# A change to a kernel

A Trainium2 kernel in raw Bass. Each change is traced through the code before it is run; then its result is given, and at the end why.

## The reference

~~~python
import numpy as np
import jax
import jax.numpy as jnp
def _softmax(x, axis=-1):
    return jax.nn.softmax(x, axis=axis)
def _gelu(x):
    return jax.nn.gelu(x, approximate=True)
def _silu(x):
    return jax.nn.silu(x)
def _sigmoid(x):
    return jax.nn.sigmoid(x)
def _layernorm(x, axis=-1, eps=1e-05):
    m = jnp.mean(x, axis=axis, keepdims=True)
    v = jnp.var(x, axis=axis, keepdims=True)
    return (x - m) / jnp.sqrt(v + eps)
def _scatter_add(tgt, idx, src, axis=0):
    return tgt.at[idx].add(src)
def _segment_sum(src, seg, n):
    return jax.ops.segment_sum(src, seg, n)
kernel_name = 'mk_sandwich_d1_jaxref_r8_dda21e'
def setup_inputs(seed: int=0):
    np.random.seed(seed)
    _w = jnp.asarray
    def _L0_attn_setup():
        import jax, jax.numpy as jnp
        import numpy as np
        B, S, D, H = (4, 256, 128, 16)
        HEAD = D // H
        DENOM = float(np.sqrt(D))
        def _split_heads(x):
            b, s, _ = x.shape
            return x.reshape(b, s, H, HEAD).transpose(0, 2, 1, 3)
        key = jax.random.key(seed)
        ks = jax.random.split(key, 5)
        scale = 1.0 / np.sqrt(D)
        return {'hidden_state': jax.random.normal(ks[0], (B, S, D), dtype=jnp.float32), 'attention_mask': jnp.ones((B, S), dtype=jnp.int32), 'w_q': jax.random.normal(ks[1], (D, D), dtype=jnp.float32) * scale, 'w_k': jax.random.normal(ks[2], (D, D), dtype=jnp.float32) * scale, 'w_v': jax.random.normal(ks[3], (D, D), dtype=jnp.float32) * scale, 'w_o': jax.random.normal(ks[4], (D, D), dtype=jnp.float32) * scale}
    _L0_attn_in = _L0_attn_setup()
    def _L0_ffn_setup():
        import jax, jax.numpy as jnp
        import numpy as np
        HIDDEN = 128
        INTER = 512
        NUM_EXPERTS = 8
        TOP_K = 2
        EPS = 1e-05
        def _layer_norm(x, g, b):
            m = jnp.mean(x, axis=-1, keepdims=True)
            v = jnp.mean(jnp.square(x - m), axis=-1, keepdims=True)
            return (x - m) * jax.lax.rsqrt(v + EPS) * g + b
        key = jax.random.key(seed)
        ks = jax.random.split(key, 8)
        s = 0.02
        return {'x': jax.random.normal(ks[0], (4, 256, HIDDEN), dtype=jnp.float32), 'ln1_g': jnp.ones((HIDDEN,), jnp.float32), 'ln1_b': jnp.zeros((HIDDEN,), jnp.float32), 'attn_w': jax.random.normal(ks[1], (HIDDEN, HIDDEN), jnp.float32) * s, 'ln2_g': jnp.ones((HIDDEN,), jnp.float32), 'ln2_b': jnp.zeros((HIDDEN,), jnp.float32), 'gate_w': jax.random.normal(ks[2], (NUM_EXPERTS, HIDDEN), jnp.float32) * s, 'gate_proj': jax.random.normal(ks[3], (NUM_EXPERTS, INTER, HIDDEN), jnp.float32) * s, 'up_proj': jax.random.normal(ks[4], (NUM_EXPERTS, INTER, HIDDEN), jnp.float32) * s, 'down_proj': jax.random.normal(ks[5], (NUM_EXPERTS, HIDDEN, INTER), jnp.float32) * s}
    _L0_ffn_in = _L0_ffn_setup()
    _d = {'L0_attn_hidden_state': _L0_attn_in['hidden_state'], 'L0_attn_attention_mask': _L0_attn_in['attention_mask'], 'L0_attn_w_q': _L0_attn_in['w_q'], 'L0_attn_w_k': _L0_attn_in['w_k'], 'L0_attn_w_v': _L0_attn_in['w_v'], 'L0_attn_w_o': _L0_attn_in['w_o'], 'L0_ffn_ln1_g': _L0_ffn_in['ln1_g'], 'L0_ffn_ln1_b': _L0_ffn_in['ln1_b'], 'L0_ffn_attn_w': _L0_ffn_in['attn_w'], 'L0_ffn_ln2_g': _L0_ffn_in['ln2_g'], 'L0_ffn_ln2_b': _L0_ffn_in['ln2_b'], 'L0_ffn_gate_w': _L0_ffn_in['gate_w'], 'L0_ffn_gate_proj': _L0_ffn_in['gate_proj'], 'L0_ffn_up_proj': _L0_ffn_in['up_proj'], 'L0_ffn_down_proj': _L0_ffn_in['down_proj']}
    _x0 = _d['L0_attn_hidden_state']
    _d['L0_attn_hidden_state'] = jax.random.normal(jax.random.fold_in(jax.random.key(seed), 1), (8, 256, 128), dtype=_x0.dtype)
    del _x0
    return _d
def reference(L0_attn_hidden_state, L0_attn_attention_mask, L0_attn_w_q, L0_attn_w_k, L0_attn_w_v, L0_attn_w_o, L0_ffn_ln1_g, L0_ffn_ln1_b, L0_ffn_attn_w, L0_ffn_ln2_g, L0_ffn_ln2_b, L0_ffn_gate_w, L0_ffn_gate_proj, L0_ffn_up_proj, L0_ffn_down_proj):
    def _L0_attn_ref(hidden_state, attention_mask, w_q, w_k, w_v, w_o):
        import jax, jax.numpy as jnp
        import numpy as np
        B, S, D, H = (4, 256, 128, 16)
        HEAD = D // H
        DENOM = float(np.sqrt(D))
        def _split_heads(x):
            b, s, _ = x.shape
            return x.reshape(b, s, H, HEAD).transpose(0, 2, 1, 3)
        q = _split_heads(hidden_state @ w_q.T)
        k = _split_heads(hidden_state @ w_k.T)
        v = _split_heads(hidden_state @ w_v.T)
        qk = jnp.einsum('bhqd,bhkd->bhqk', q, k) / DENOM
        attn = jax.nn.softmax(qk, axis=-1)
        ctx = jnp.einsum('bhqk,bhkd->bhqd', attn, v)
        ctx = ctx.transpose(0, 2, 1, 3).reshape(hidden_state.shape[0], hidden_state.shape[1], D)
        return ctx @ w_o.T
    def _L0_ffn_ref(x, ln1_g, ln1_b, attn_w, ln2_g, ln2_b, gate_w, gate_proj, up_proj, down_proj):
        import jax, jax.numpy as jnp
        import numpy as np
        HIDDEN = 128
        INTER = 512
        NUM_EXPERTS = 8
        TOP_K = 2
        EPS = 1e-05
        def _layer_norm(x, g, b):
            m = jnp.mean(x, axis=-1, keepdims=True)
            v = jnp.mean(jnp.square(x - m), axis=-1, keepdims=True)
            return (x - m) * jax.lax.rsqrt(v + EPS) * g + b
        B, S, H = x.shape
        h = x + jnp.einsum('bsh,oh->bso', _layer_norm(x, ln1_g, ln1_b), attn_w)
        t = _layer_norm(h, ln2_g, ln2_b).reshape(-1, H)
        T = t.shape[0]
        logits = jnp.einsum('th,eh->te', t, gate_w)
        top_vals, top_idx = jax.lax.top_k(logits, TOP_K)
        rw = jax.nn.softmax(top_vals, axis=-1)
        comb = jnp.zeros((T, NUM_EXPERTS), dtype=t.dtype)
        comb = comb.at[jnp.arange(T)[:, None], top_idx].add(rw)
        out = jnp.zeros_like(t)
        for e in range(NUM_EXPERTS):
            g = jnp.einsum('th,ih->ti', t, gate_proj[e])
            u = jnp.einsum('th,ih->ti', t, up_proj[e])
            oe = jnp.einsum('ti,hi->th', jax.nn.silu(g) * u, down_proj[e])
            out = out + comb[:, e:e + 1] * oe
        return h + out.reshape(B, S, H)
    x = L0_attn_hidden_state
    x = x + _layernorm(_L0_attn_ref(_layernorm(x, axis=-1), L0_attn_attention_mask, L0_attn_w_q, L0_attn_w_k, L0_attn_w_v, L0_attn_w_o), axis=-1)
    x = x + _layernorm(_L0_ffn_ref(_layernorm(x, axis=-1), L0_ffn_ln1_g, L0_ffn_ln1_b, L0_ffn_attn_w, L0_ffn_ln2_g, L0_ffn_ln2_b, L0_ffn_gate_w, L0_ffn_gate_proj, L0_ffn_up_proj, L0_ffn_down_proj), axis=-1)
    return x
_drawn_inputs = setup_inputs
def setup_inputs(seed=0):
    import zlib
    import numpy as np
    out = dict(_drawn_inputs(seed))
    spreads = {'L0_ffn_ln1_g': (1.0, 0.6),
     'L0_ffn_ln1_b': (0.0, 0.8),
     'L0_ffn_ln2_g': (1.0, 0.6),
     'L0_ffn_ln2_b': (0.0, 0.8)}
    factors = {'L0_ffn_gate_w': 8.0,
     'L0_ffn_gate_proj': 8.0,
     'L0_ffn_up_proj': 8.0,
     'L0_ffn_down_proj': 8.0}
    for name, (base, spread) in spreads.items():
        noise = np.random.default_rng([zlib.crc32(name.encode()), seed]).standard_normal(out[name].shape)
        drawn = base * np.exp(spread * noise) if base else spread * noise
        out[name] = jnp.asarray(drawn.astype(out[name].dtype))
    for name, factor in factors.items():
        out[name] = (out[name] * factor).astype(out[name].dtype)
    return out
~~~

## The kernel

This version passes the check below. Parts that the changes do not touch are left out, as marked.

~~~python
from contextlib import ExitStack
import concourse.bass as bass
from concourse import mybir
P = 128
F32 = mybir.dt.float32
BF16 = mybir.dt.bfloat16
U32 = mybir.dt.uint32
I32 = mybir.dt.int32
ALU = mybir.AluOpType
ACT = mybir.ActivationFunctionType
AX = mybir.AxisListType
# ... lines 12 to 17 stand in the diff
EXPERTS = 8
TOP = 2
LAG = 2
RING = 4
ROW = 132
C_IDENT, C_UPPER, C_ONES, C_IOTA, C_REGION, C_DEST = 0, 128, 256, 384, 400, 416
C_LOWER, C_STEP, C_TILE, C_PAD, C_SHARE, C_END = 424, 488, 504, 544, 676, 684
class Batch:
    def __init__(self, n, parity, pair):
        self.n, self.parity, self.pair = n, parity, pair
    def plus(self, d):
        p = self.parity + d
        return Batch(self.n + d, p % 2, self.pair + p // 2)
def fixed(n):
    return Batch(n, n % 2, n // 2)
class Tile:
    def __init__(self, n, slot, round_):
        self.n, self.slot, self.parity, self.round = n, slot, slot % 2, round_
    def plus(self, d):
        s = self.slot + d
        return Tile(self.n + d, s % RING, self.round + s // RING)
def fixed_tile(n):
    return Tile(n, n % RING, n // RING)
def block_kernel(nc, x, wqk, wv, wo, attn_w, gate_w, norms, gate_up, down, consts, out):
    NB, S, D = x.shape
    QT = S // P
    NT = NB * QT
    TOKENS = NB * S
    INTER = down.shape[1] // EXPERTS
# ... lines 47 to 50 left out
    SCALE = 1.0 / float(D) ** 0.5
# ... lines 52 to 56 left out
    ys = nc.dram_tensor("routed_results", [TOP * TOKENS, D], F32, kind="Internal").ap()
    ctx = ExitStack()
    with ctx:
        def sb(name, shape, dt=F32):
            return ctx.enter_context(nc.sbuf_tensor(name, shape, dt))
        def bank(name):
            return ctx.enter_context(nc.psum_tensor(name, [P, 512], F32))
        def sem(name):
            return ctx.enter_context(nc.semaphore(name))
# ... lines 66 to 72 left out
        neg_half = sb("neg_half", [P, NT])
# ... lines 74 to 84 left out
        x2_sb = sb("x2_sb", [P, NT, D])
        h_sb = sb("h_sb", [P, NT, D])
# ... lines 87 to 95 left out
        stacks = sb("stacks", [P, 2, 2, HEADS, S], BF16)
        q_stack, k_stack = stacks[:, 0], stacks[:, 1]
# ... lines 98 to 134 left out
        before = sb("before", [P, 2, EXPERTS], BF16)
# ... lines 136 to 139 left out
        slot = sb("slot", [P, 2, TOP * QT], U32)
        gate_up_sb = sb("gate_up_sb", [P, EXPERTS * 2 * INTER])
        down_sb = sb("down_sb", [P, EXPERTS * INTER])
# ... lines 143 to 156 left out
        rows_in = sb("rows_in", [P, RING, ROW])
# ... lines 158 to 160 left out
        hidT = sb("hidT", [P, 2, INTER])
        dest = sb("dest", [P, RING], U32)
        weight = sb("weight", [P, RING])
        res = sb("res", [P, RING, D])
        room = stacks[:, :, :, :, :].rearrange("p w a h s -> p (w a h s)").bitcast(F32)
# ... lines 166 to 177 stand in the diff
        s_cst, s_wqk, s_wvo, s_wffn = sem("consts_in"), sem("wqk_in"), sem("small_weights_in"), sem("ffn_weights_in")
        s_xin = [sem("x_in_0"), sem("x_in_1"), sem("x_in_rest")]
        s_const_b, s_stack_ones, s_vzero, s_rows0 = sem("bf16_consts"), sem("stack_ones"), sem("v_ones"), sem("rows_cleared")
        s_xst, s_xmv, s_xve, s_xr = sem("x_stats"), sem("x_mean_var"), sem("x_var_eps"), sem("x_rstd")
        s_half = sem("exponents_ready")
        s_xnb, s_xnow, s_ynb, s_znb, s_hnb = sem("x_bias"), sem("x_scales_at_hand"), sem("y_bias"), sem("z_bias"), sem("h_bias")
        s_xn, s_xnT_ps, s_xnT = sem("x_normed"), sem("xT_in_psum"), sem("xT_in_sbuf")
        s_qk_ps, s_hi, s_rest, s_mid, s_lo = sem("qk_in_psum"), sem("high_part"), sem("rest_after_high"), sem("middle_part"), sem("low_part")
        s_parts = [sem("parts_in_dram_0"), sem("parts_in_dram_1")]
        s_stack = [[sem(f"stack_in_{p}{f}") for f in range(2)] for p in range(2)]
        s_v_ps, s_v = sem("v_in_psum"), sem("v_in_sbuf")
        s_smax_ps, s_smax = sem("max_scores_in_psum"), sem("max_found")
        s_sh_hi, s_sh, s_shT_ps, s_shT = sem("shift_high"), sem("shift_low"), sem("shiftT_in_psum"), sem("shiftT_in_sbuf")
        s_shin = [sem("shift_rows_in_0"), sem("shift_rows_in_1")]
        s_sexp_ps, s_exp, s_pv = sem("exp_scores_in_psum"), sem("probs_ready"), sem("pv_group_done")
        s_u = sem("pv_bank_copied")
        s_uT, s_den, s_ctx = sem("ctx_tile_in_psum"), sem("denominators_inverted"), sem("ctx_tile_ready")
        s_ctxT_ps, s_ctxT, s_y_ps, s_y = sem("ctxT_in_psum"), sem("ctxT_in_sbuf"), sem("y_in_psum"), sem("y_in_sbuf")
        s_yst, s_ymv, s_yve, s_yr, s_yn, s_x2 = sem("y_stats"), sem("y_mean_var"), sem("y_var_eps"), sem("y_rstd"), sem("y_normed"), sem("x2_ready")
        s_zst, s_zmv, s_zve, s_zr, s_z, s_zn = sem("x2_stats"), sem("x2_mean_var"), sem("x2_var_eps"), sem("x2_rstd"), sem("z_ready"), sem("z_normed")
        s_znT_ps, s_znT, s_aw_ps, s_h = sem("znT_in_psum"), sem("znT_in_sbuf"), sem("attn_w_in_psum"), sem("h_ready")
        s_hst, s_hmv, s_hve, s_hr, s_hn = sem("h_stats"), sem("h_mean_var"), sem("h_var_eps"), sem("h_rstd"), sem("h_normed")
        s_tT_ps, s_tT, s_lg_ps, s_lg = sem("tT_in_psum"), sem("tT_in_sbuf"), sem("logits_in_psum"), sem("logits_in_sbuf")
        s_top, s_idx, s_oh, s_chb, s_inb, s_bef = sem("top_values"), sem("top_indices"), sem("one_hots"), sem("chosen_bf16"), sem("batch_counted"), sem("counts_before")
        s_gap, s_gape, s_gaps, s_w0, s_w1 = sem("logit_gap"), sem("gap_exp"), sem("gap_sum"), sem("weight_0"), sem("weight_1")
        s_pl_ps, s_pl, s_slot = sem("places_in_psum"), sem("chosen_places_in_sbuf"), sem("slots_ready")
        s_hn2, s_dst = sem("rows_copied"), sem("destinations_written")
        s_scat = [sem("rows_scattered_0"), sem("rows_scattered_1")]
        s_cnt_ps, s_tab = sem("counts_in_psum"), sem("table_step")
        s_pad = sem("padding_written")
        s_rin = [sem(f"rows_in_{i}") for i in range(RING)]
        s_wn, s_rT_ps, s_rT = sem("expert_weights_placed"), sem("rowsT_in_psum"), sem("rowsT_in_sbuf")
# ... lines 210 to 222 stand in the diff
            return SCATTER * (b.pair + 1) + 16 * b.parity
        def wait(eng, s, value, own=False):
            if not isinstance(value, int) or value > 0:
                eng.wait_ge(s, value)
                if own and not isinstance(value, int):
                    eng.nop(nofuse=True)
        def pipeline(eng, step):
            step(fixed(-1), a=True, m=True, e=False, c=False, d=False, first=True)
            step(fixed(0), a=True, m=True, e=True, c=False, d=False)
            step(fixed(1), a=True, m=True, e=True, c=True, d=False)
            with eng.Fori(0, (NB - 4) // 2) as i:
                step(Batch(i * 2 + 2, 0, i + 1), a=True, m=True, e=True, c=True, d=True)
                step(Batch(i * 2 + 3, 1, i + 1), a=True, m=True, e=True, c=True, d=True)
            step(fixed(NB - 2), a=False, m=True, e=True, c=True, d=True)
            step(fixed(NB - 1), a=False, m=False, e=True, c=True, d=True)
            step(fixed(NB), a=False, m=False, e=False, c=True, d=True)
            step(fixed(NB + 1), a=False, m=False, e=False, c=False, d=True)
        def max_turn(s, m, e, h):
            if h < LAG:
                return (s, HEADS - LAG + h) if e else None
            return (s.plus(1), h - LAG) if m else None
        def tiles(eng, body):
            for n in range(RING):
                body(fixed_tile(n), first=n == 0)
            with eng.Fori(1, TILES // RING - 1) as i:
                for slot in range(RING):
# ... lines 249 to 258 stand in the diff
        def _(sp):
            sp.dma_start(x_sb[:, 0:QT, :], x[0].rearrange("(t p) d -> p t d", p=P)).then_inc(s_xin[0], 16)
            sp.dma_start(cst[:, :], consts).then_inc(s_cst, 16)
            sp.dma_start(wqk_sb[:, :, :], wqk).then_inc(s_wqk, 16)
            sp.dma_start(x_sb[:, QT:2 * QT, :], x[1].rearrange("(t p) d -> p t d", p=P)).then_inc(s_xin[1], 16)
            sp.dma_start(wv_sb[:, :], wv).then_inc(s_wvo, 16)
            sp.dma_start(wo_sb[:, :], wo).then_inc(s_wvo, 16)
            sp.dma_start(attn_w_sb[:, :], attn_w).then_inc(s_wvo, 16)
            sp.dma_start(gate_w_sb[:, :], gate_w).then_inc(s_wvo, 16)
            sp.dma_start(norms_sb[:, :], norms).then_inc(s_wvo, 16)
            sp.dma_start(x_sb[:, 2 * QT:NT, :], x[2:NB].rearrange("b (t p) d -> p (b t) d", p=P)).then_inc(s_xin[2], 16)
            def send_parts(b):
                wait(sp, s_lo, b.n + 1, own=True)
                for f in range(2):
                    sp.dma_start(parts_dram[b.parity, f].rearrange("w i c t -> c (w i) t"),
                                 parts[64 * f:64 * f + 64, b.parity].rearrange("c w i t -> c (w i) t")).then_inc(s_parts[f], 16)
            def stack(b, f, between=lambda: None):
                wait(sp, s_parts[f], 16 * (b.n + 1), own=True)
                wait(sp, s_sexp_ps, (b.n - 2) * HEADS + HD * f + HD, own=True)
                k_parts = parts_dram[b.parity, f, 1].rearrange("i (d s) t -> (i d) (s t)", s=HD)
                sp.dma_start(k_stack[0:STACK, b.parity, HD * f:HD * f + HD, :],
                             k_parts.unsqueeze(0).to_broadcast([PARTS, PARTS * HD, HD * S])).then_inc(s_stack[b.parity][f], 16)
                for i in range(PARTS):
# ... lines 282 to 284 left out
                    sp.dma_start(q_stack[24 * i:24 * i + 24, b.parity, HD * f:HD * f + HD, :],
                                 q_part.unsqueeze(0).to_broadcast([PARTS, HD, HD * S])).then_inc(s_stack[b.parity][f], 16)
            def shift_rows(b, f):
                wait(sp, s_shT, 2 * b.n + f + 1, own=True)
                sp.dma_start(q_stack[STACK:STACK + SHIFT_ROWS, b.parity, HD * f:HD * f + HD, :], shiftT[:, f, :]
                             ).then_inc(s_shin[f], 16)
            def step(s, a, m, e, c, d, first=False):
                if first:
                    for b in (s.plus(1), s.plus(2)):
# ... lines 294 to 304 stand in the diff
                elif m:
# ... lines 306 to 313 stand in the diff
                row = sp.value_load(pad_at[0:1, e_:e_ + 1], min_val=0, max_val=EXPERTS * REGION - P)
                sp.dma_start(xs[bass.ds(row, P), :], cst[:, C_PAD:C_PAD + ROW]).then_inc(s_pad, 16)
            sp.wait_ge(s_pad, 16 * EXPERTS)
            for p in range(2):
                sp.wait_ge(s_scat[p], scattered(fixed(NB - 2 + p)))
            def load_rows(t, first=False, last=False):
                row = sp.value_load(table[0:1, 0, at(t.n)], min_val=0, max_val=EXPERTS * REGION)
                wait(sp, s_rT_ps, t.n - RING + 1, own=True)
                wait(sp, s_aux, t.n - RING + 1, own=True)
                sp.dma_start(rows_in[:, t.slot, :], xs[bass.ds(row, P), :]).then_inc(s_rin[t.slot], 16)
# ... lines 324 to 344 stand in the diff
            def shift_T(b, f, before_this):
                pe.wait_ge(s_sh, 2 * b.n + f + 1)
                before_this()
                for t in range(QT):
# ... lines 349 to 367 left out
            def max_scores(b, h):
                if h % 8 == 0:
                    pe.wait_ge(s_stack[b.parity][h // 8], 16 * 4 * (b.pair + 1))
# ... lines 371 to 429 left out
            def step(s, a, m, e, c, d, first=False):
                A, M, C, D_ = s.plus(2), s.plus(1), s.plus(-1), s.plus(-2)
                nothing = lambda: None
                if first:
                    x_T(M, nothing)
                    project_qk(M)
                    x_T(A, lambda: wait(pe, s_rest, M.n + 1))
                    project_qk(A)
                for h in range(HEADS):
# ... lines 439 to 449 left out
                    if h == 2 and a and e:
                        x_T(A, lambda: wait(pe, s_shT, 2 * s.n + 1))
                    if h == 3 and e:
                        shift_T(s, 1, (lambda: wait(pe, s_xnT, A.n + 1)) if a else (lambda: wait(pe, s_shT, 2 * s.n + 1)))
                    if h == 2 and d:
                        if not m:
                            wait(pe, s_pl, D_.n)
# ... lines 457 to 471 left out
                    if h == 9 and m:
                        project_v(M, (lambda: wait(pe, s_rest, A.n + 1)) if a else (lambda: wait(pe, s_shT, 2 * s.n + 2)))
                    if h == 9 and e:
                        pv(s, 1)
                    if h == 9 and d:
                        h_T(D_)
                    if h == 11 and m:
                        shift_T(M, 0, lambda: wait(pe, s_v, M.n + 1))
                    if h == 11 and d:
                        two_tiles(D_, ps_d, s_tT, D_.n + 1, tT, gate_w_sb[:, :], EXPERTS, s_lg_ps)
                    if h == 13 and e:
                        pv(s, 2)
                    if h == 15 and d:
                        wait(pe, s_lg, D_.n + 1)
                        places(D_)
            pe.wait_ge(s_cst, 16)
            pe.wait_ge(s_const_b, 3)
            pe.wait_ge(s_wqk, 16)
            pe.wait_ge(s_wvo, 16 * 5)
            pipeline(pe, step)
            pe.wait_ge(s_bef, NB + 1)
# ... lines 493 to 499 stand in the diff
                wait(pe, s_rT, t.n - 1)
                nc.tensor.transpose(ps_rT[p][:, 0:P], rows_in[:, t.slot, 0:P], ident).then_inc(s_rT_ps, 1)
            def gate_and_up(t):
                p = t.parity
# ... lines 504 to 512 left out
            def down_product(t):
                p = t.parity
                col = pe.value_load(table[0:1, 2, at(t.n)], min_val=0, max_val=(EXPERTS - 1) * INTER)
# ... lines 516 to 533 left out
        def _(act):
# ... lines 535 to 543 left out
            def normed(src, dst, r, nb, done):
                for t in range(QT):
                    nc.scalar.activation(dst(t), src(t), ACT.Identity, bias=nb(t), scale=r(t)).then_inc(done, 1)
# ... lines 547 to 568 left out
            def exps(b, h):
# ... lines 570 to 573 left out
                nc.scalar.activation(probs[:, h % 8, :, :].rearrange("p t s -> p (t s)"), ps_exp[h % 2][:, :], ACT.Exp,
                                     scale=SCALE).then_inc(s_exp, 1)
# ... lines 576 to 586 left out
            def affine(b, ready, dst, done, k):
                wait(act, ready, b.n + 1)
                nc.scalar.activation(dst, ps_d[:, 0:S], ACT.Identity, bias=norms_sb[:, k + 1:k + 2],
                                     scale=norms_sb[:, k:k + 1]).then_inc(done, 1)
# ... lines 591 to 593 left out
            def step(s, a, m, e, c, d, first=False):
                A, M, C, D_ = s.plus(2), s.plus(1), s.plus(-1), s.plus(-2)
# ... lines 596 to 606 left out
                for h in range(HEADS):
# ... lines 608 to 637 left out
                    if h == 14 and d:
                        gap_exp(D_)
            act.wait_ge(s_half, 1)
            nc.scalar.activation(table_loaded[:, :], neg_half[:, 0:1], ACT.Exp)
            pipeline(act, step)
            def row_T(t):
                wait(act, s_rT_ps, t.n + 1)
                wait(act, s_up, t.n - 1)
                nc.scalar.activation(rT[:, t.parity, :], ps_rT[t.parity][:, 0:P], ACT.Identity, bias=norms_sb[:, 3:4],
                                     scale=norms_sb[:, 2:3]).then_inc(s_rT, 1)
            def silu_of(t, first=False, last=False):
                if first:
                    row_T(t)
                if not last:
                    row_T(t.plus(1))
                wait(act, s_gate, t.n + 1)
# ... lines 654 to 664 stand in the diff
                for t in range(QT):
                    nc.vector.bn_stats(st[:, t, :], src(t)).then_inc(s_st, 1)
                wait(dve, s_st, 2 * b.n + 2, own=True)
                for t in range(QT):
                    nc.vector.bn_aggr(mv[:, t, :], st[:, t, :]).then_inc(s_mv, 1)
            def x_stats(first, last):
                for t in range(first, last):
                    nc.vector.bn_stats(x_st[:, t, :], x_sb[:, t, :]).then_inc(s_xst, 1)
                dve.wait_ge(s_xst, last)
                for t in range(first, last):
                    nc.vector.bn_aggr(x_mv[:, t, :], x_st[:, t, :]).then_inc(s_xmv, 1)
            def x_scales(b):
                dve.wait_ge(s_xnb, min(b.n + 1, 3) if isinstance(b.n, int) else 3)
                nc.vector.tensor_copy(x_now[:, b.parity], x_rn[:, :, tiles_of(b)]).then_inc(s_xnow, 1)
# ... lines 679 to 713 left out
            def h_out(b):
                wait(dve, s_aw_ps, b.n + 1)
                nc.vector.tensor_tensor(h_sb[:, tiles_of(b), :], ps_d[:, 0:S].rearrange("p (t d) -> p t d", t=QT), z[:, :, :],
                                        ALU.add).then_inc(s_h, 1)
                wait(dve, s_h, b.n + 1, own=True)
# ... lines 719 to 721 left out
            def top_two(b):
                wait(dve, s_lg, b.n + 1, own=True)
                for t in range(QT):
                    nc.vector.max(top8[:, t, :], logits[:, t, :]).then_inc(s_top, 1)
                wait(dve, s_top, 2 * b.n + 2, own=True)
# ... lines 727 to 729 left out
            def one_hots(b):
                wait(dve, s_idx, 2 * b.n + 2)
                nc.vector.tensor_tensor(chosen[:, :, :, :], iota8.unsqueeze(1).to_broadcast([P, TOP, QT, EXPERTS]),
                                        idx8[:, :, 0:TOP].rearrange("p t k -> p k t").unsqueeze(3).to_broadcast([P, TOP, QT, EXPERTS]),
                                        ALU.is_equal).then_inc(s_oh, 1)
            def both_choices(b):
                wait(dve, s_oh, b.n + 1)
                nc.vector.tensor_tensor(chosen_b[:, b.parity], chosen[:, 0], chosen[:, 1], ALU.add).then_inc(s_chb, 1)
            def slots_and_counts(b):
                wait(dve, s_pl_ps, b.n + 1)
                nc.vector.tensor_tensor(place_c[:, :, :], chosen[:, :, :, :].rearrange("p c t e -> p c (t e)"),
                                        ps_d[:, 0:16].unsqueeze(1).to_broadcast([P, TOP, 16]), ALU.mult).then_inc(s_pl, 1)
                wait(dve, s_chb, b.n + 1)
                nc.vector.tensor_tensor(in_batch[:, :], chosen_b[:, b.parity, 0, :], chosen_b[:, b.parity, 1, :], ALU.add).then_inc(s_inb, 1)
                wait(dve, s_pl, b.n + 1)
                with nc.allow_low_precision(reason="the sum is a whole number below 2 ** 24"):
                    nc.vector.tensor_reduce(slot[:, b.parity, :], place_c[:, :, :].rearrange("p c (t e) -> p (c t) e", e=EXPERTS),
                                            AX.X, ALU.add).then_inc(s_slot, 1)
                wait(dve, s_inb, b.n + 1)
                nc.vector.tensor_tensor(before[:, 1 - b.parity, :], before[:, b.parity, :], in_batch[:, :], ALU.add).then_inc(s_bef, 1)
# ... lines 750 to 757 stand in the diff
                    x_stats(2 * QT, NT)
                for h in range(HEADS):
                    if h == 0 and a and not first:
                        x_scales(A)
# ... lines 762 to 768 left out
                    if h == 0 and d:
                        zn_of(D_)
# ... lines 771 to 776 left out
                    if h == 4 and d:
                        wait(dve, s_z, 2 * D_.n + 2)
# ... lines 779 to 785 left out
                    if h == 9 and c:
                        wait(dve, s_y, C.n + 1, own=True)
# ... lines 788 to 794 left out
                    if h == 12 and d:
                        top_two(D_)
                    if h == 12 and d:
                        one_hots(D_)
                    if h == 13 and d:
                        both_choices(D_)
                    if h == 13 and c:
                        wait(dve, s_x2, C.n + 1, own=True)
                        stats(C, lambda t: x2_sb[:, tile_at(C, t), :], z_st, z_mv, s_zst, s_zmv)
                    if h == 15 and d:
                        slots_and_counts(D_)
            dve.wait_ge(s_cst, 16)
            nc.vector.tensor_copy(ident_b[:, :], ident).then_inc(s_const_b, 1)
            nc.vector.tensor_copy(upper_b[:, :], cst[:, C_UPPER:C_UPPER + P]).then_inc(s_const_b, 1)
            nc.vector.tensor_copy(ones_b[:, :], cst[:, C_ONES:C_ONES + P]).then_inc(s_const_b, 1)
            nc.vector.tensor_copy(before[:, 0, :], cst[:, C_SHARE:C_END]).then_inc(s_bef, 1)
            dve.wait_ge(s_bef, 1)
# ... lines 812 to 818 stand in the diff
                steps[0] += 1
                instruction.then_inc(s_tab, 1)
                dve.wait_ge(s_tab, steps[0])
            def row_of(column, n):
                return cst[:, column:column + n]
# ... lines 824 to 828 left out
            link(nc.vector.tensor_reduce(n_tiles[:, :], tile_gt[:, :, :], AX.X, ALU.add))
            link(nc.vector.tensor_tensor(tile_lo[:, :, :], n_tiles[:, :].unsqueeze(1).to_broadcast([P, EXPERTS, EXPERTS]), tri, ALU.mult))
            link(nc.vector.tensor_reduce(tile_end[:, :], tile_lo[:, :, :], AX.X, ALU.add))
# ... lines 832 to 835 left out
            link(nc.vector.tensor_reduce(tile_e[:, :], past[:, :, :], AX.X, ALU.add))
            link(nc.vector.tensor_reduce(tile_s[:, :], past_n[:, :, :], AX.X, ALU.add))
            link(nc.vector.tensor_tensor(tile_row[:, 0, :], row_of(C_TILE, TILES), tile_s[:, :], ALU.subtract))
            link(nc.vector.tensor_scalar(tile_w[:, 1, :], tile_e[:, :], EXPERTS - 0.5, float(P), ALU.is_lt, ALU.mult))
            link(nc.vector.tensor_tensor(tile_row[:, 1, :], tile_row[:, 0, :], tile_w[:, 1, :], ALU.mult))
            link(nc.vector.scalar_tensor_tensor(table[:, 0, :], tile_e[:, :], float(REGION), tile_row[:, 1, :], ALU.mult, ALU.add))
            link(nc.vector.tensor_scalar(table[:, 1, :], tile_e[:, :], float(EXPERTS - 1), float(2 * INTER), ALU.min, ALU.mult))
# ... lines 843 to 849 stand in the diff
                wait(dve, s_ysc[p], t.round * 16)
                nc.vector.tensor_copy(dest[:, p:p + 1], rows_in[:, p, P + 1:P + 2])
                nc.vector.tensor_copy(weight[:, p:p + 1], rows_in[:, p, P:P + 1]).then_inc(s_aux, 1)
            def hidden(t):
# ... lines 854 to 858 left out
            def result(t):
                p = t.slot
# ... lines 861 to 863 left out
            def place_weights(t):
                col = dve.value_load(table[0:1, 1, at(t.n)], min_val=0, max_val=(EXPERTS - 1) * 2 * INTER)
                wait(dve, s_up, t.n - 1)
                nc.vector.tensor_copy(w_now[:, t.parity, :], gate_up_sb[:, bass.ds(col, 2 * INTER)]).then_inc(s_wn, 1)
            def tile_elementwise(t, first=False, last=False):
                if first:
                    place_weights(t)
                if not last:
                    place_weights(t.plus(1))
                aux(t)
                hidden(t)
                if not first:
                    result(t.plus(-1))
# ... lines 877 to 895 stand in the diff
                wait(pool, s_mv, 2 * b.n + 2, own=True)
                nc.gpsimd.tensor_scalar(ve[:, :], mv[:, :, 1], EPS, None, ALU.add).then_inc(s_ve, 1)
                nc.gpsimd.tensor_scalar(nm[:, :], mv[:, :, 0], -1.0, None, ALU.mult).then_inc(s_ve, 1)
                wait(pool, s_ve, 2 * b.n + 2, own=True)
                nc.gpsimd.tensor_tensor(r[:, :], ve[:, :], neg_half[:, 0:QT], ALU.pow).then_inc(s_r, 1)
                wait(pool, s_r, b.n + 1, own=True)
                nc.gpsimd.tensor_tensor(nb[:, :], nm[:, :], r[:, :], ALU.mult).then_inc(s_nb, 1)
            def low_part(b):
                wait(pool, s_mid, b.n + 1, own=True)
                nc.gpsimd.tensor_tensor(parts[:, b.parity, :, 2, :], rest1[:, :, :], parts[:, b.parity, :, 1, :],
                                        ALU.subtract).then_inc(s_lo, 1)
            def x_rstd(first, last, count):
                pool.wait_ge(s_xmv, last)
                nc.gpsimd.tensor_scalar(x_ve[:, first:last], x_mv[:, first:last, 1], EPS, None, ALU.add).then_inc(s_xve, 1)
                nc.gpsimd.tensor_scalar(neg_mean[:, first:last], x_mv[:, first:last, 0], -1.0, None, ALU.mult).then_inc(s_xve, 1)
                pool.wait_ge(s_xve, 2 * count)
                nc.gpsimd.tensor_tensor(x_rn[:, 0, first:last], x_ve[:, first:last], neg_half[:, 0:last - first], ALU.pow).then_inc(s_xr, 1)
# ... lines 913 to 915 left out
            def x2(b):
                wait(pool, s_yn, 2 * b.n + 2, own=True)
                nc.gpsimd.tensor_tensor(x2_sb[:, tiles_of(b), :], yn[:, :, :], x_sb[:, tiles_of(b), :], ALU.add).then_inc(s_x2, 1)
            def z_rstd(b):
                wait(pool, s_zmv, 2 * b.n + 2, own=True)
                nc.gpsimd.tensor_scalar(z_ve[:, 0, :], z_mv[:, :, 1], EPS, None, ALU.add).then_inc(s_zve, 1)
                nc.gpsimd.tensor_scalar(z_ve[:, 1, :], z_mv[:, :, 1], 1.0 + EPS, EPS * EPS, ALU.mult, ALU.add).then_inc(s_zve, 1)
                nc.gpsimd.tensor_scalar(neg_mean_z[:, :], z_mv[:, :, 0], -1.0, None, ALU.mult).then_inc(s_zve, 1)
                wait(pool, s_zve, 3 * b.n + 3, own=True)
                nc.gpsimd.tensor_tensor(z_r[:, :, :].rearrange("p a t -> p (a t)"), z_ve[:, :, :].rearrange("p a t -> p (a t)"),
                                        neg_half[:, 0:2 * QT], ALU.pow).then_inc(s_zr, 1)
                wait(pool, s_zr, b.n + 1, own=True)
                nc.gpsimd.tensor_tensor(z_nb[:, :], neg_mean_z[:, :], z_r[:, 0, :], ALU.mult).then_inc(s_znb, 1)
            def copy_rows(b):
                wait(pool, s_hn, 2 * b.n + 2, own=True)
                nc.gpsimd.tensor_scalar(rows[:, b.parity, :, 1, 0:P], rows[:, b.parity, :, 0, 0:P], 1.0, 0.0, ALU.mult, ALU.add).then_inc(s_hn2, 1)
                at = rows[:, b.parity, :, :, P + 1]
                nc.gpsimd.tensor_scalar(at, at, float(2 * S), None, ALU.add).then_inc(s_dst, 1)
            def weights(b):
                wait(pool, s_gape, b.n + 1, own=True)
                nc.gpsimd.tensor_scalar(gap_s[:, :], gap_e[:, :], 1.0, None, ALU.add).then_inc(s_gaps, 1)
                wait(pool, s_gaps, b.n + 1, own=True)
                nc.gpsimd.tensor_tensor(rows[:, b.parity, :, 0, P], gap_s[:, :], neg_one[:, :], ALU.pow).then_inc(s_w0, 1)
                wait(pool, s_w0, b.n + 1, own=True)
                nc.gpsimd.tensor_tensor(rows[:, b.parity, :, 1, P], gap_e[:, :], rows[:, b.parity, :, 0, P], ALU.mult).then_inc(s_w1, 1)
            def scatter(b):
                wait(pool, s_hn2, b.n + 1, own=True)
                wait(pool, s_dst, b.n + 1, own=True)
                wait(pool, s_w1, b.n + 1, own=True)
                wait(pool, s_slot, b.n + 1, own=True)
# ... lines 946 to 952 left out
            def step(s, a, m, e, c, d, first=False):
                C, D_ = s.plus(-1), s.plus(-2)
                if first:
                    low_part(s.plus(1))
                    low_part(s.plus(2))
# ... lines 958 to 963 left out
                    pool.wait_ge(s_cst, 16)
                    nc.gpsimd.tensor_copy(rows[:, :, :, :, P + 1], cst[:, C_DEST:C_DEST + 8].rearrange("p (a t c) -> p a t c", a=2, t=QT)
                                          ).then_inc(s_rows0, 1)
                    pool.wait_ge(s_rows0, 2)
# ... lines 968 to 974 stand in the diff
                if a and e:
                    low_part(s.plus(2))
                if d:
                    copy_rows(D_)
# ... lines 979 to 982 left out
                if d:
                    weights(D_)
                    scatter(D_)
            nc.gpsimd.memset(neg_half[:, :], -0.5).then_inc(s_half, 1)
# ... lines 987 to 989 left out
            nc.gpsimd.memset(stacks[:, 0].rearrange("p a h s -> p (a h s)").bitcast(F32), 0.0).then_inc(s_stack_ones, 1)
            pipeline(pool, step)
            pool.wait_ge(s_tab, TABLE_STEPS)
            def scatter_results(t):
                p = t.slot
                wait(pool, s_res, t.n + 1, own=True)
                nc.gpsimd.indirect_dma_start(
                    out=ys[:, :], out_offset=bass.IndirectOffsetOnAxis(ap=dest[:, p:p + 1], axis=0),
                    in_=res[:, p, :], in_offset=None,
                    bounds_check=TOP * TOKENS - 1, oob_is_err=False).then_inc(s_ysc[p], 16)
            def tile_moves(t, first=False, last=False):
                if not first:
                    scatter_results(t.plus(-1))
# ... lines 1003 to 1027 stand in the diff
    c[:, C_UPPER:C_UPPER + P] = np.triu(np.ones((P, P)), 1)
    c[:, C_ONES:C_ONES + P] = 1.0
    c[:, C_IOTA:C_IOTA + 16] = np.tile(np.arange(EXPERTS), 2)
    c[:, C_REGION:C_REGION + 16] = np.tile(np.arange(EXPERTS) * region, 2)
    for parity in range(2):
        for t in range(2):
            for k in range(TOP):
# ... lines 1035 to 1039 left out
    c[:, C_PAD + P + 1] = TOP * tokens
    return c
def layouts(np, v):
# ... lines 1043 to 1048 left out
    gate_up = np.stack([gate, up], axis=2).reshape(d, -1)
    down = v["L0_ffn_down_proj"].transpose(0, 2, 1)
    down = down.reshape(EXPERTS, -1, P, d).transpose(2, 0, 1, 3).reshape(P, -1)
# ... lines 1052 to 1073 left out
~~~

## The check

Each version is built for the chip and then run in the instruction-level simulator with its race detector on. The run must end, and the outputs must be finite and agree with the reference within bounds. A version can fail by a data race, a semaphore race, a deadlock, NaN or inf, wrong values, a read of memory that it has not written, or a refusal by the build. The simulator fills memory that was never written with NaN and refuses most reads of bytes that still belong to an earlier tile. The race detector takes semaphore waits and drains, with what follows from them, as order. Queue order serves between TensorE's matmuls and transposes, except in the row-tile case below; on another engine it does not order a compute instruction's write after an earlier compute instruction's read, whatever the distance. It also counts as data races, when nothing orders them, two engines on one PSUM bank and 32-partition quadrant, reads included; two matmuls from different row tiles of one tiling mode into one bank and quadrant; and two Pool instructions in which different Q7 cores both read or both write the same 16 partitions, the cores being counted from each operand's start partition. A wait on an engine's compute instruction covers its earlier compute instructions. Most reads of SBUF or PSUM bytes last written under another tensor's name are refused, padding included.

## Change 1, to the kernel above

~~~diff
--- before.py
+++ after.py
@@ -12,6 +12,7 @@
 EPS = 1e-5
 HEADS = 16
 HD = 8
+TWO_ONES = 1.0019378662109375
 PARTS = 3
 STACK = PARTS * PARTS * HD
 SHIFT_ROWS = 2
@@ -166,12 +167,12 @@
         ya = room[:, 0:TOP * NT * D].rearrange("p (c t d) -> p c t d", c=TOP, d=D)
         o1 = on = room[:, TOP * NT * D:(TOP + 1) * NT * D].rearrange("p (t d) -> p t d", d=D)
         o2 = x3 = room[:, (TOP + 1) * NT * D:(TOP + 2) * NT * D].rearrange("p (t d) -> p t d", d=D)
-        o_st = sb("o_st", [P, RING, QT, 6])
-        o_mv = sb("o_mv", [P, RING, QT, 2])
-        o_ve = sb("o_ve", [P, RING, QT])
-        neg_mean_o = sb("neg_mean_o", [P, RING, QT])
-        o_r = sb("o_r", [P, RING, QT])
-        o_nb = sb("o_nb", [P, RING, QT])
+        o_st = sb("o_st", [P, 2, 2 * QT, 6])
+        o_mv = sb("o_mv", [P, 2, 2 * QT, 2])
+        o_ve = sb("o_ve", [P, 2, 2 * QT])
+        neg_mean_o = sb("neg_mean_o", [P, 2, 2 * QT])
+        o_r = sb("o_r", [P, 2, 2 * QT])
+        o_nb = sb("o_nb", [P, 2, 2 * QT])
         ps = [bank(f"ps{i}") for i in range(8)]
         ps_max, ps_exp, ps_pv, ps_a, ps_c, ps_d = ps[0:2], ps[2:4], ps[4], ps[5], ps[6], ps[7]
         ps_gate, ps_up, ps_rT, ps_res = ps[0:2], ps[2:4], ps[4:6], ps[6:8]
@@ -210,13 +211,16 @@
         s_gate, s_up, s_silu, s_hid = sem("gate_in_psum"), sem("up_in_psum"), sem("silu_ready"), sem("hidden_ready")
         s_res_ps, s_aux, s_res = sem("result_in_psum"), sem("weight_and_destination"), sem("result_ready")
         s_ysc = [sem(f"results_scattered_{i}") for i in range(RING)]
-        s_ya = [sem(f"results_in_{i}") for i in range(RING)]
+        s_ya = [sem("results_in_0"), sem("results_in_1")]
         s_o1, s_o2, s_ost, s_omv, s_ove, s_or, s_on, s_x3 = (sem("h_plus_first"), sem("ffn_out"), sem("ffn_stats"), sem("ffn_mean_var"),
                                                             sem("ffn_var_eps"), sem("ffn_rstd"), sem("ffn_normed"), sem("x3_ready"))
         s_onb, s_out = sem("ffn_bias"), sem("out_written")
         block = ctx.enter_context(nc.Block())
         def tiles_of(b):
             return at(b.n * QT, QT)
+        UT = 2 * QT
+        def unit(u):
+            return at(u.n * UT, UT)
         def tile_at(b, t):
             return at(b.n * QT + t)
         def scattered(b):
@@ -249,10 +253,10 @@
                     body(Tile(i * RING + slot, slot, i))
             for n in range(TILES - RING, TILES):
                 body(fixed_tile(n), last=n == TILES - 1)
-        def batches(eng, body):
-            with eng.Fori(0, NB // RING) as i:
-                for slot in range(RING):
-                    body(Tile(i * RING + slot, slot, i))
+        def units(eng, body):
+            with eng.Fori(0, NB // 4) as i:
+                for slot in range(2):
+                    body(Tile(i * 2 + slot, slot, i))
         def at(n, k=1):
             return slice(n, n + k) if isinstance(n, int) else bass.ds(n, k)
         @block.sync
@@ -294,11 +298,14 @@
                         send_parts(b)
                         stack(b, 0)
                         stack(b, 1)
-                    sp.dma_start(down_sb[:, :], down).then_inc(s_wffn, 16)
                     shift_rows(s.plus(1), 0)
                     return
                 if e:
                     shift_rows(s, 1)
+                    for w_sb, w in ((gate_up_sb, gate_up), (down_sb, down)):
+                        share = w.shape[1] // NB
+                        cols = slice(s.n * share, s.n * share + share) if isinstance(s.n, int) else bass.ds(s.n * share, share)
+                        sp.dma_start(w_sb[:, cols], w[:, cols]).then_inc(s_wffn, 16)
                 if a:
                     send_parts(s.plus(2))
                     stack(s.plus(2), 0, between=lambda: shift_rows(s.plus(1), 0))
@@ -306,8 +313,7 @@
                     shift_rows(s.plus(1), 0)
                 if a:
                     stack(s.plus(2), 1)
-            sp.dma_start(gate_up_sb[:, :], gate_up).then_inc(s_wffn, 16)
-            sp.wait_ge(s_stack_ones, 2)
+            sp.wait_ge(s_stack_ones, 3)
             pipeline(sp, step)
             sp.wait_ge(s_tab, TABLE_STEPS)
             for e_ in range(EXPERTS):
@@ -324,21 +330,21 @@
             tiles(sp, load_rows)
             for s_ in s_ysc:
                 sp.wait_ge(s_, TILES // RING * 16)
-            ys_v = ys.rearrange("(c b t p) d -> b p c t d", c=TOP, t=QT, p=P)
-            out_v = out.rearrange("b (t p) d -> b p t d", p=P)
-            def load(b):
+            ys_v = ys.rearrange("(c t p) d -> p c t d", c=TOP, p=P)
+            out_v = out.rearrange("b (t p) d -> p (b t) d", p=P)
+            def load(n):
                 for c in range(TOP):
-                    sp.dma_start(ya[:, c, tiles_of(b), :], ys_v[at(b.n), :, c, :, :].rearrange("b p t d -> (b p) t d")
-                                 ).then_inc(s_ya[b.slot], 16)
-            def store(b):
-                wait(sp, s_x3, b.n + 1, own=True)
-                sp.dma_start(out_v[at(b.n)].rearrange("b p t d -> (b p) t d"), x3[:, tiles_of(b), :]).then_inc(s_out, 16)
-            for n in range(RING):
-                load(fixed_tile(n))
-            for n in range(RING, NB):
-                sp.wait_ge(s_onb, n - RING + 1)
-                load(fixed_tile(n))
-            batches(sp, store)
+                    sp.dma_start(ya[:, c, n * UT:n * UT + UT, :], ys_v[:, c, n * UT:n * UT + UT, :]).then_inc(s_ya[n % 2], 16)
+            def store(u):
+                for k in range(2):
+                    wait(sp, s_x3, 2 * u.n + k + 1, own=True)
+                    tiles_ = at(u.n * UT + k * QT, QT)
+                    sp.dma_start(out_v[:, tiles_, :], x3[:, tiles_, :]).then_inc(s_out, 16)
+            for n in range(NB // 2):
+                if n >= 2:
+                    sp.wait_ge(s_onb, n - 1)
+                load(n)
+            units(sp, store)
             sp.wait_ge(s_out, 16 * NB)
         @block.tensor
         def _(pe):
@@ -493,7 +499,7 @@
             pe.wait_ge(s_pl, NB)
             nc.tensor.matmul(ps_c[:, 0:EXPERTS], ones_b[:, :], before[:, NB % 2, :], start=True, stop=True).then_inc(s_cnt_ps, 1)
             pe.wait_ge(s_tab, TABLE_STEPS)
-            pe.wait_ge(s_wffn, 32)
+            pe.wait_ge(s_wffn, 32 * NB)
             def rows_T(t):
                 p = t.parity
                 wait(pe, s_rin[t.slot], t.round * 16 + 16)
@@ -654,11 +660,12 @@
                 wait(act, s_hid, t.n - 1)
                 nc.scalar.activation(silu[:, t.parity, :], ps_gate[t.parity][:, :], ACT.Silu).then_inc(s_silu, 1)
             tiles(act, silu_of)
-            def normed_o(b):
-                wait(act, s_onb, b.n + 1)
-                normed(lambda t: o2[:, tile_at(b, t), :], lambda t: on[:, tile_at(b, t), :],
-                       lambda t: o_r[:, b.slot, t:t + 1], lambda t: o_nb[:, b.slot, t:t + 1], s_on)
-            batches(act, normed_o)
+            def normed_o(u):
+                wait(act, s_onb, u.n + 1)
+                for t in range(UT):
+                    nc.scalar.activation(on[:, at(u.n * UT + t), :], o2[:, at(u.n * UT + t), :], ACT.Identity,
+                                         bias=o_nb[:, u.slot, t:t + 1], scale=o_r[:, u.slot, t:t + 1]).then_inc(s_on, 1)
+            units(act, normed_o)
         @block.vector
         def _(dve):
             def stats(b, src, st, mv, s_st, s_mv):
@@ -750,8 +757,6 @@
             def step(s, a, m, e, c, d, first=False):
                 A, M, C, D_ = s.plus(2), s.plus(1), s.plus(-1), s.plus(-2)
                 if first:
-                    x_scales(M)
-                    x_scales(A)
                     rest_of(M)
                     rest_of(A)
                     dve.wait_ge(s_xin[2], 16)
@@ -812,7 +817,10 @@
             for b in range(2):
                 dve.wait_ge(s_xin[b], 16)
                 x_stats(b * QT, b * QT + QT)
-            nc.vector.memset(k_stack, 1.0).then_inc(s_stack_ones, 1)
+            for b in range(2):
+                x_scales(fixed(b))
+            for p in range(2):
+                nc.vector.memset(stacks[:, 1, p].rearrange("p h s -> p (h s)").bitcast(F32), TWO_ONES).then_inc(s_stack_ones, 1)
             pipeline(dve, step)
             steps = [0]
             def link(instruction):
@@ -843,7 +851,7 @@
             link(nc.vector.tensor_scalar(table[:, 2, :], tile_e[:, :], float(EXPERTS - 1), float(INTER), ALU.min, ALU.mult))
             link(nc.vector.tensor_tensor(pad_at[:, :], cnt[:, :], region_base[:, 0:EXPERTS], ALU.add))
             assert steps[0] == TABLE_STEPS
-            dve.wait_ge(s_wffn, 32)
+            dve.wait_ge(s_wffn, 32 * NB)
             def aux(t):
                 p = t.slot
                 wait(dve, s_rin[p], t.round * 16 + 16)
@@ -877,19 +885,19 @@
                 if last:
                     result(t)
             tiles(dve, tile_elementwise)
-            def add(b):
-                n = b.n
-                dve.wait_ge(s_ya[b.slot], b.round * 32 + 32)
-                nc.vector.tensor_tensor(o1[:, tiles_of(b), :], ya[:, 0, tiles_of(b), :], h_sb[:, tiles_of(b), :], ALU.add).then_inc(s_o1, 1)
+            def add(u):
+                n, p = u.n, u.slot
+                dve.wait_ge(s_ya[p], u.round * 32 + 32)
+                nc.vector.tensor_tensor(o1[:, unit(u), :], ya[:, 0, unit(u), :], h_sb[:, unit(u), :], ALU.add).then_inc(s_o1, 1)
                 wait(dve, s_o1, n + 1)
-                nc.vector.tensor_tensor(o2[:, tiles_of(b), :], ya[:, 1, tiles_of(b), :], o1[:, tiles_of(b), :], ALU.add).then_inc(s_o2, 1)
+                nc.vector.tensor_tensor(o2[:, unit(u), :], ya[:, 1, unit(u), :], o1[:, unit(u), :], ALU.add).then_inc(s_o2, 1)
                 wait(dve, s_o2, n + 1, own=True)
-                for t in range(QT):
-                    nc.vector.bn_stats(o_st[:, b.slot, t, :], o2[:, tile_at(b, t), :]).then_inc(s_ost, 1)
-                wait(dve, s_ost, n * 2 + 2, own=True)
-                for t in range(QT):
-                    nc.vector.bn_aggr(o_mv[:, b.slot, t, :], o_st[:, b.slot, t, :]).then_inc(s_omv, 1)
-            batches(dve, add)
+                for t in range(UT):
+                    nc.vector.bn_stats(o_st[:, p, t, :], o2[:, at(n * UT + t), :]).then_inc(s_ost, 1)
+                wait(dve, s_ost, n * UT + UT, own=True)
+                for t in range(UT):
+                    nc.vector.bn_aggr(o_mv[:, p, t, :], o_st[:, p, t, :]).then_inc(s_omv, 1)
+            units(dve, add)
         @block.gpsimd
         def _(pool):
             def rstd(b, mv, ve, nm, r, nb, s_mv, s_ve, s_r, s_nb):
@@ -968,7 +976,7 @@
                     nc.gpsimd.dma_start(xs[EXPERTS * REGION:EXPERTS * REGION + P, :], cst[:, C_PAD:C_PAD + ROW]).then_inc(s_scat[1], 16)
                     x_rstd(2 * QT, NT, 3)
                 if d:
-                    prev = D_.plus(-1)
+                    prev = D_.plus(-2 if isinstance(D_.n, int) else -1)
                     if not isinstance(prev.n, int) or prev.n >= 0:
                         wait(pool, s_scat[prev.parity], scattered(prev), own=True)
                     rstd(D_, h_mv, h_ve, neg_mean_h, h_r, h_nb, s_hmv, s_hve, s_hr, s_hnb)
@@ -1003,25 +1011,20 @@
                 if last:
                     scatter_results(t)
             tiles(pool, tile_moves)
-            def rstd_o(b):
-                n, p = b.n, b.slot
-                wait(pool, s_omv, n * 2 + 2, own=True)
+            def finish(u):
+                n, p = u.n, u.slot
+                wait(pool, s_omv, n * UT + UT, own=True)
                 nc.gpsimd.tensor_scalar(o_ve[:, p, :], o_mv[:, p, :, 1], EPS, None, ALU.add).then_inc(s_ove, 1)
                 nc.gpsimd.tensor_scalar(neg_mean_o[:, p, :], o_mv[:, p, :, 0], -1.0, None, ALU.mult).then_inc(s_ove, 1)
                 wait(pool, s_ove, 2 * n + 2, own=True)
-                nc.gpsimd.tensor_tensor(o_r[:, p, :], o_ve[:, p, :], neg_half[:, 0:QT], ALU.pow).then_inc(s_or, 1)
+                nc.gpsimd.tensor_tensor(o_r[:, p, :], o_ve[:, p, :], neg_half[:, 0:UT], ALU.pow).then_inc(s_or, 1)
                 wait(pool, s_or, n + 1, own=True)
                 nc.gpsimd.tensor_tensor(o_nb[:, p, :], neg_mean_o[:, p, :], o_r[:, p, :], ALU.mult).then_inc(s_onb, 1)
-            def finish(b):
-                wait(pool, s_on, b.n * 2 + 2, own=True)
-                nc.gpsimd.tensor_tensor(x3[:, tiles_of(b), :], on[:, tiles_of(b), :], x2_sb[:, tiles_of(b), :], ALU.add).then_inc(s_x3, 1)
-            with pool.Fori(0, NB // RING) as i:
-                for first_ in range(0, RING, 2):
-                    pair = [Tile(i * RING + first_ + k, first_ + k, i) for k in range(2)]
-                    for b in pair:
-                        rstd_o(b)
-                    for b in pair:
-                        finish(b)
+                for k in range(2):
+                    tiles_ = at(n * UT + k * QT, QT)
+                    wait(pool, s_on, n * UT + k * QT + QT, own=True)
+                    nc.gpsimd.tensor_tensor(x3[:, tiles_, :], on[:, tiles_, :], x2_sb[:, tiles_, :], ALU.add).then_inc(s_x3, 1)
+            units(pool, finish)
 def constants(np, tokens, batch, region):
     c = np.zeros((P, C_END), np.float32)
     c[:, C_IDENT:C_IDENT + P] = np.eye(P)
~~~

### Trace

1. The diff, hunk by hunk.
 - `TWO_ONES` is added.
 - `o_st` to `o_nb` go from four slots of QT to two slots of 2*QT.
 - `s_ya` goes from four to two semaphores; `UT` and `unit` are new.
 - `batches` becomes `units`, 2 slots over NB // 4 trips.
 - SP: the whole weight loads are split into one share per step, and the `s_stack_ones` wait goes from 2 to 3. Result loads and stores go by unit.
 - PE and DVE: the `s_wffn` wait becomes 32 * NB.
 - ACT: `normed_o` goes by unit.
 - DVE: `x_scales` for batches 0 and 1 moves before the pipeline, and the memset is split in two as fp32. `add` goes by unit.
 - Pool: `prev` becomes D_-2 in fixed steps; `rstd_o` and `finish` merge.

2. Sizes. x is (8, 256, 128), so NB = 8, QT = 2, NT = 16, UT = 4, INTER = 512. `o_st` holds 4*2*6 = 48 floats before and 2*4*6 = 48 after, and the others are equal likewise. SBUF does not grow.

3. Memset value. bf16 1.0 is 0x3F80, and the pair is 0x3F803F80 = 1 + 16256/2^23 = 1 + 127/65536 = 1.0019378662109375. Both halves read as 1.0. Each `stacks[:, 1, p]` is 16*256 bf16 = 2048 words, and p = 0, 1 cover `k_stack`. The bytes carry the same tensor's name. Increments: Pool 1, DVE 2, total 3, which SP awaits. An exact total cannot be met by a subset.

4. Can the earlier `x_scales` deadlock? It awaits `s_xnb` of 1, then 2, from Pool's `x_rstd`. The calls for the first two batches are in left-out lines. Pool's `first` step opens with `low_part`, which awaits `s_mid`. That follows the high part's remainder, and `rest_of(M)` stood after both `x_scales` in the old code. The two `x_rstd` calls must therefore precede Pool's pipeline. They need `s_xmv` from `x_stats`, which DVE still issues before the moved lines. Nothing waits in a circle. `x_now[0]` and `x_now[1]` have no earlier reader.

5. Weight shares. Steps with `e` are 0, 1, the loop's 2 to 5, then 6 and 7: eight. `gate_up` has 8192 columns, share 1024; `down` has 4096, share 512. Step 0 writes 0:1024, step 4 4096:5120, step 7 7168:8192. Increments are 8*2*16 = 256 = 32 * 8. DMAs in flight share `s_wffn`; the Trainium skill's DMA page warns that partial counts prove nothing, but both waits ask for the full 256. `gate_up_sb` is read by DVE and `down_sb` by PE, both behind that wait. The `first` branch returns before these lines, so there is no extra share.

6. Pool's `prev`. Which buffers does the removed wait on D_-1 guard? `rows` and `slot` are indexed by parity, so the last scatter reading them is D_-2. Steps with `d` run D_ = 0 to 3 in the loop, unchanged, and 4 to 7 fixed.
 - D_ = 4 awaits batch 2 on `s_scat[0]`; D_ = 5 awaits batch 3 on `s_scat[1]`; D_ = 6 and 7 await 4 and 5. At each wait no later scatter of that parity has been issued, so the count is unambiguous.
 - DVE's write of `slot` for D_ follows `s_hnb`, ACT's normed rows, the logits and `places`, hence this wait. Closed.

7. Two batches' scatters can now be in flight into `xs`. Chosen places are unique, so rows differ. Could the detector treat an indirect write as all of `xs`? In the passing code SP's padding writes to `xs` are issued after `s_tab` but before the `s_scat` waits, so batch 7's scatter was already unordered against writes there. Distinct rows are thus accepted. SP still awaits both final counts before reading.

8. Tail loads. Unit n takes tiles 4n to 4n+3. `(c t p)` with t = 16 names the same rows as `(c b t p)`. `s_ya[n % 2]` gains 32 per unit; DVE awaits 32, 32, 64, 64. Before load(2), SP awaits `s_onb` >= 1, which follows DVE's first wait; load(3) awaits 2. No increment can meet an earlier wait. Loads 0 and 1 need nothing from the tail, so units 0 and 1 can finish and let SP go on; `finish` needs no store.

9. Slot reuse, unit 2 over unit 0.
 - `o_st[0]`: DVE's bn_stats must follow the old bn_aggr. DVE waited on `s_ya[0]` >= 64, whose load followed `s_onb` >= 1, which followed `s_omv` >= 4. Closed.
 - `o_mv[0]`: Pool's reads precede its `s_onb`, same chain.
 - `neg_mean_o[0]`: read by the instruction giving `s_onb` 1; the chain returns to Pool through `s_omv` >= 12.
 - `o_r`, `o_nb`: ACT's reads for unit 0 are covered by Pool's `s_on` >= 4.
 Units 1 and 3 repeat this with 2, 8 and 16.

10. Shared names. `o2 = x3`: Pool writes x3 tiles 4n+2k and the next after `s_on` >= 4n+2k+2, so ACT has read them, and bn_stats was covered by `s_omv`. `o1 = on`: ACT writes after `s_onb`, when DVE's second add is done. `neg_half[:, 0:4]` lies within 16 columns.

11. Counts. `s_on` gains 4 per unit, `s_x3` 2, and store waits 2n+k+1, ending at 8. Stores: 4*2*16 = 128 = 16 * NB. `b (t p) d -> p (b t) d` merges because b's stride is twice t's; the x load uses that form. The last `unit` is 12:16.

12. Forecast. No fault was found. The riskiest new access is reuse of `o_st`, `o_mv` and `neg_mean_o` with two slots, closed by `sp.wait_ge(s_onb, n - 1)` and DVE's `s_ya` wait. The left-out Pool lines and dynamic-offset weight DMAs leave slight doubt. The version should pass.

Verdict before the run: it passes the check (chance of passing: 86 in 100).

### Result

The version passed the check.

## Why change 1 passed

A near version gave wrong values:

~~~text
output 0 (8, 256, 128): relative error 4.691e-01 (under 2e-2 is asked for); farthest at (4, 234, 71): -2.9307804107666016 for 3.2238612174987793
~~~

From that version to this one:

~~~diff
--- before.py
+++ after.py
@@ -13,5 +13,5 @@
 HEADS = 16
 HD = 8
-TWO_ONES = 1.00196075439453125
+TWO_ONES = 1.0019378662109375
 PARTS = 3
 STACK = PARTS * PARTS * HD
~~~

The easiest place to break is the new packed constant. `memset(stacks[:, 1, p]...bitcast(F32), TWO_ONES)` writes one fp32 word over two bf16 elements, so both halves must be bf16 1.0, pattern 0x3F80. `TWO_ONES = 1.0019378662109375` is 1 + 16256/2^23, word 0x3F803F80: both halves are 1.0.

The near version's 1.00196075439453125 is 1 + 16448/2^23, word 0x3F804040. Its low half is bf16 3.0, its high half 1.0. The load into `k_stack[0:STACK, ...]` overwrites rows 0 to 71. Rows 72 and 73, opposite the two rows that `shift_rows` puts into `q_stack`, keep the memset. The shift is then likely tripled for one of every two neighbouring keys (the even one, if the low half comes first). Softmax cancels a shift only when it is the same for all keys of a query, so the probabilities change but stay finite. This fits the message: relative error 4.691e-01 with no NaN. The constant is the only differing line. The matmuls that form the scores read by `exps`, where the shift rows would enter, are left out.

The deciding rule, that a bitcast fill must give every narrow element its own correct bits, comes from the code. Ordering holds separately: one Pool and two DVE increments make exactly the 3 in `sp.wait_ge(s_stack_ones, 3)`, before SP's stack loads.

On a chip. No chip run of this version is shown, and a pass in the simulator leaves that open.

The trace in hindsight. The forecast was right. Step 3 decided it: it split 0x3F803F80 into two halves, counted 2048 words per `stacks[:, 1, p]`, and matched the three increments to SP's wait. The near run confirms that this value matters, though the step did not say which rows keep it. Step 4 inferred the place of the first `x_rstd` calls from left-out lines; the pass settles that the earlier `x_scales` calls do not deadlock in the simulator. Step 6 leaned on left-out lines for the chain from ACT's rows to `slot`, and the pass shows no race there. Step 7's open question, whether scatters in flight together count as conflicting, is settled for this checker only.

To carry over. When a fill of narrow elements is reissued through a wider bitcast, decode the constant into its bit halves and check each one, above all for rows that no later load overwrites.
